# A change to a kernel

A Trainium2 kernel in raw Bass. Each change is traced through the code before it is run; then its result is given, and at the end why.

## The inputs

From the reference program:

~~~python
kernel_name = 'mk_decoder_preln_d2_seqx_r4_7cd703'
~~~

The reference program's inputs, by name, type and shape:

~~~text
x: float32 [16, 100, 256]
ctx_1024: float32 [16, 361, 256]
mask_BxSxS2_bk1: bool [16, 100, 361]
L0_attn_w_in: float32 [128, 256]
L0_attn_w_out: float32 [256, 128]
L0_attn_w_gate: float32 [256, 256]
L0_attn_b_gate: float32 [256]
L0_attn_log_decay: float32 [64]
L0_attn_frequency: float32 [64]
L0_attn_coupling: float32 [4, 16, 16]
L0_attn_w_mlp1: float32 [1024, 256]
L0_attn_b_mlp1: float32 [1024]
L0_attn_w_mlp2: float32 [256, 1024]
L0_attn_b_mlp2: float32 [256]
L0_attn_ln1_g: float32 [256]
L0_attn_ln1_b: float32 [256]
L0_attn_ln2_g: float32 [256]
L0_attn_ln2_b: float32 [256]
L0_xattn_Wq: float32 [256, 256]
L0_xattn_bq: float32 [256]
L0_xattn_Wk: float32 [256, 256]
L0_xattn_bk: float32 [256]
L0_xattn_Wv: float32 [256, 256]
L0_xattn_bv: float32 [256]
L0_xattn_Wo: float32 [256, 256]
L0_xattn_bo: float32 [256]
L0_ffn_group_centroids: float32 [8, 256]
L0_ffn_expert_centroids: float32 [32, 256]
L0_ffn_bias: float32 [32]
L0_ffn_wg: float32 [32, 256, 512]
L0_ffn_wu: float32 [32, 256, 512]
L0_ffn_wd: float32 [32, 512, 256]
L0_ffn_sg: float32 [256, 512]
L0_ffn_su: float32 [256, 512]
L0_ffn_sd: float32 [512, 256]
L1_attn_Wq: float32 [256, 256]
L1_attn_bq: float32 [256]
L1_attn_Wk: float32 [256, 256]
L1_attn_bk: float32 [256]
L1_attn_Wv: float32 [256, 256]
L1_attn_bv: float32 [256]
L1_attn_Wo: float32 [256, 256]
L1_attn_bo: float32 [256]
L1_xattn_Wq: float32 [256, 256]
L1_xattn_bq: float32 [256]
L1_xattn_Wk: float32 [256, 256]
L1_xattn_bk: float32 [256]
L1_xattn_Wv: float32 [256, 256]
L1_xattn_bv: float32 [256]
L1_xattn_Wo: float32 [256, 256]
L1_xattn_bo: float32 [256]
L1_ffn_gate_w: float32 [8, 256]
L1_ffn_gate_b: float32 [8]
L1_ffn_expert_bias: float32 [8]
L1_ffn_w1: float32 [8, 256, 1024]
L1_ffn_b1: float32 [8, 1024]
L1_ffn_w2: float32 [8, 1024, 256]
L1_ffn_b2: float32 [8, 256]
~~~

## The kernel

This version passes the check below. Parts that the changes do not touch are left out, as marked.

~~~python
from contextlib import contextmanager
import numpy as np
import concourse.bass as bass
from concourse import mybir
from concourse.alu_op_type import AluOpType as ALU
F32 = mybir.dt.float32
BF16 = mybir.dt.bfloat16
I32 = mybir.dt.int32
U32 = mybir.dt.uint32
U8 = mybir.dt.uint8
ACT = mybir.ActivationFunctionType
AX = mybir.AxisListType
P = 128
B, T, D = 16, 100, 256
G = 4
# ... lines 16 to 18 left out
H, DH = 16, 16
# ... lines 20 to 66 left out
BWIDTHS = [("ident_b", P), ("tile_diag", G * T), ("head_sel", H), ("before", T), ("ones_b", T)]
# ... lines 68 to 76 left out
SHIFT_ROW = 6 * DH
# ... lines 78 to 177 left out
    before = np.zeros((P, T), np.float32)
    before[:T] = (t[:, None] < t[None, :])
    c = {"ident_b": np.eye(P), "tile_diag": big.reshape(P, -1), "head_sel": head_sel,
         "before": before, "ones_b": np.ones((P, T))}
# ... lines 182 to 200 left out
        self.ins = ins
# ... lines 202 to 246 left out
    def sem(name):
        made.append(nc.alloc_semaphore(f"{label}_{name}"))
        return made[-1]
    def sbuf(name, shape, dt=F32):
        cm = nc.sbuf_tensor(f"{label}_{name}", shape, dt)
        cms.append(cm)
        return cm.__enter__()
# ... lines 254 to 277 left out
        NC_ = E0 + NGRP
# ... lines 279 to 369 left out
        v_norm = [sem(f"v_norm{k}") for k in range(3)]
        pe_xt = sem("pe_xt")
# ... lines 372 to 381 left out
        v_out = sem("v_out")
# ... lines 383 to 409 left out
        bank = [psum(f"bank{k}", [P, 512]) for k in range(8)]
# ... lines 411 to 413 left out
        def earlier(engine, semaphore, n, per=1):
            if not (isinstance(n, int) and n == 1):
                engine.wait_ge(semaphore, n * per - per)
        def wait_unit(engine, semaphore, n, u, back=0):
# ... lines 418 to 717 left out
def stage_queries(prog, layer):
# ... lines 719 to 723 left out
    NK = len(KINDS)
    STORED = (KD * len(Q_PARTS) * 16, KD * 16)
    with stage(nc, f"queries{layer}") as (sem, sbuf, psum):
        x_in, v_stat, g_rstd, v_norm = sem("x_in"), sem("v_stat"), sem("g_rstd"), sem("v_norm")
        v_link, v_apart = [sem(f"v_link{k}") for k in range(2)], sem("v_apart")
        pe_xt, a_xt, v_xt = sem("pe_xt"), sem("a_xt"), sem("v_xt")
# ... lines 730 to 749 left out
        bank = [psum(f"bank{k}", [P, 512]) for k in range(8)]
        def banks_of(kind, rot, m):
            return bank[(2 + 4 * kind + 2 * rot + m) % 8][:, 0:GT]
        def earlier(engine, semaphore, n, per=1):
# ... lines 754 to 924 left out
def stage_attention(prog, layer):
# ... lines 926 to 928 left out
    NK = (S2, T, S2)[layer]
    x_dram, out_dram = prog.x[(1, 3, 4)[layer]], prog.x[(2, 4, 5)[layer]]
    v_src = prog.xn_t if layer == 1 else prog.ins["ctx_t"]
    NKT = -(-NK // P)
    KEYS = [(k * P, min(P, NK - k * P)) for k in range(NKT)]
# ... lines 934 to 937 left out
    HB = min(512 // NK, 4)
    NU = H // (2 * HB)
    NQ = H // G
    NPU = NQ * NKT
    HH = H // 2
    at_unit = {-(-(u + 1) * (NPU - (NKT > 1)) // NU) - 1: u for u in range(NU)}
    if NKT > 1:
        LAST_AV, SHIFT_B, ROWS, TURN, OUT, SHIFT_A = 1, 2, 3, 5, 7, 9
        av_at = {3 * g + 4: g for g in range(NQ - 1)}
    else:
        LAST_AV, SHIFT_B, ROWS, TURN, OUT, SHIFT_A = 0, 0, 1, 2, 3, 3
        av_at = {g + 1: g for g in range(NQ - 1)}
    with stage(nc, f"attn{layer}") as (sem, sbuf, psum):
        def pair(label):
            return [sem(f"{label}{s}") for s in range(2)]
# ... lines 953 to 955 left out
        pe_score, v_max = pair("pe_score"), pair("v_max")
        v_split = [pair(f"v_split{h}_") for h in range(2)]
        pe_shift = [pair(f"pe_shift{h}_") for h in range(2)]
        a_shift = [pair(f"a_shift{h}_") for h in range(2)]
        pe_val, v_val = pair("pe_val"), pair("v_val")
# ... lines 961 to 963 left out
        pe_rows, v_rows, pe_turn, v_turn, pe_out, v_out = (
            pair(n) for n in ("pe_rows", "v_rows", "pe_turn", "v_turn", "pe_out", "v_out"))
# ... lines 966 to 977 left out
        val = [sbuf(f"val{s}", [P, NKT, H, 2 * DH]) for s in range(2)]
        prob = sbuf("prob", [P, 2, NKT, GT])
        nmax = [sbuf(f"nmax{s}", [T, H]) for s in range(2)]
        split = [[sbuf(f"split{h}_{s}", [T, 2, H], BF16) for s in range(2)] for h in range(2)]
# ... lines 982 to 989 left out
        ps_score = psum("ps_score", [P, 4, 512])
        ps_prob = [psum(f"ps_prob{k}", [P, 512]) for k in range(2)]
        ps_acc = psum("ps_acc", [P, 512])
        ps_misc = psum("ps_misc", [P, 512])
        ident, ident_b = prog.w("ident"), prog.c("ident_b")
# ... lines 995 to 1073 left out
                def score_unit(s, n, u, n_cur):
                    if u == 0 or u == NU // 2:
                        pe.wait_ge(half_in[2 * u // NU][s], n * (16 + 16 * len(K_PARTS)))
                    if u >= 2:
                        pe.wait_ge(v_max[s], n * NU - NU + u - 1)
                    elif n_cur is not None:
                        pe.wait_ge(v_val[1 - s], n_cur)
                    for j in range(2):
                        for hh in range(HB):
                            h = (u * 2 + j) * HB + hh
                            out = ps_score[0:WIDE_Q, (u % 2) * 2 + j, hh * NK:(hh + 1) * NK]
                            at_q, at_k = h % HH * T, h % HH * NK
                            ins = nc.tensor.matmul(out, q_sb[s][0:SHIFT_ROW, h // HH, at_q:at_q + WIDE_Q],
                                                   k_sb[s][0:SHIFT_ROW, h // HH, at_k:at_k + NK],
                                                   start=True, stop=True)
                    ins.then_inc(pe_score[s], 1)
                def values(s, n):
                    pe.wait_ge(src_in[s], n * 16)
                    for t, (at, rows_) in enumerate(KEYS):
                        if t % 2 == 0:
                            pe.wait_ge(v_max[s], n * NU - (1 if len(KEYS) > 2 and t < 2 else 0))
                        for k in range(KD):
                            ins = nc.tensor.matmul(ps_score[0:rows_, t, 0:D], src[s][:, k, at:at + rows_],
                                                   prog.w(f"{name}_wv", KD)[:, k, :], start=(k == 0), stop=(k == KD - 1))
                        ins.then_inc(pe_val[s], 1)
                def shift_rows(s, n, h):
                    pe.wait_ge(v_split[h][s], n)
                    nc.tensor.transpose(ps_misc[:].bitcast(BF16)[SHIFT_ROW:P, 0:T],
                                        split[h][s][:].rearrange("t a h -> t (a h)"), ident_b[0:T, 0:T]
                                        ).then_inc(pe_shift[h][s], 1)
# ... lines 1104 to 1203 left out
                def shift_rows(s, n, h):
                    act.wait_ge(pe_shift[h][s], n)
                    nc.scalar.copy(by_head(q_sb[s], h, T)[SHIFT_ROW:P],
                                   ps_misc[:].bitcast(BF16)[SHIFT_ROW:P, 0:T].unsqueeze(1).broadcast_to([32, HH, T])
                                   ).then_inc(a_shift[h][s], 1)
# ... lines 1209 to 1259 left out
                def split_shift(s, n, h):
                    here = nmax[s][:, h * HH:(h + 1) * HH]
                    ve.wait_ge(v_max[s], n * NU - NU + (h + 1) * NU // 2)
                    nc.vector.tensor_copy(split[h][s][:, 0, h * HH:(h + 1) * HH], here).then_inc(v_link[2 + h][s], 1)
                    ve.wait_ge(v_link[2 + h][s], n)
                    nc.vector.tensor_tensor(split[h][s][:, 1, h * HH:(h + 1) * HH], here,
                                            split[h][s][:, 0, h * HH:(h + 1) * HH], ALU.subtract
                                            ).then_inc(v_split[h][s], 1)
                def values(s, n):
                    for t, (_, rows_) in enumerate(KEYS):
                        ve.wait_ge(pe_val[s], n * NKT - (NKT - 1 - t))
                        ins = nc.vector.tensor_tensor(
                            val[s][0:rows_, t, :, 0:DH], ps_score[0:rows_, t, 0:D].rearrange("p (h d) -> p h d", h=H),
                            prog.w(f"{name}_bv_row")[0:rows_].rearrange("p (h d) -> p h d", h=H), ALU.add)
                    ins.then_inc(v_val[s], 1)
# ... lines 1275 to 1353 left out
def stage_self(prog):
    nc = prog.nc
    NQ = H // G
    HH = H // 2
    NU = NQ
# ... lines 1359 to 1370 left out
    SCORE_AT = {0: (0,), 1: (1, 2), 2: (3,)}
    AV_AT = {1: 0, 2: 1, 3: 2}
    LAST_AV, ROWS, TURN, OUT, SHIFT, VALUES = 0, 1, 2, 3, 3, 3
# ... lines 1374 to 1389 left out
    with stage(nc, "self") as (sem, sbuf, psum):
        def pair(label):
            return [sem(f"{label}{s}") for s in range(2)]
# ... lines 1393 to 1396 left out
        v_stats, v_mean, v_var, g_rstd, v_norm = (sem(n) for n in ("v_stats", "v_mean", "v_var", "g_rstd", "v_norm"))
# ... lines 1398 to 1404 left out
        g_base, pe_score, v_max, v_coarse, v_split, pe_shift, a_shift = (
            sem(n) for n in ("g_base", "pe_score", "v_max", "v_coarse", "v_split", "pe_shift", "a_shift"))
        pe_val, a_val, pe_prob, a_prob, pe_av, a_acc = (
            sem(n) for n in ("pe_val", "a_val", "pe_prob", "a_prob", "pe_av", "a_acc"))
        pe_rows, v_den, v_rows, pe_turn, a_turn, pe_out, v_out = (
# ... lines 1410 to 1434 left out
        val = [sbuf(f"val{s}", [P, H, 2 * DH]) for s in range(2)]
        prob = sbuf("prob", [P, 2, GT])
        nmax = [sbuf(f"nmax{s}", [T, H]) for s in range(2)]
        split = [sbuf(f"split{s}", [T, 2, H], BF16) for s in range(2)]
# ... lines 1439 to 1444 left out
        ps_score = [psum(f"ps_score{k}", [P, 512]) for k in range(2)]
        ps_prob = [psum(f"ps_prob{k}", [P, 512]) for k in range(2)]
        ps_acc = psum("ps_acc", [P, 512])
        ps_misc = psum("ps_misc", [P, 512])
        ring = [psum(f"ring{k}", [P, 512]) for k in range(2)]
        ident, ident_b = prog.w("ident"), prog.c("ident_b")
# ... lines 1451 to 1458 left out
        def here(b):
# ... lines 1460 to 1462 left out
        with nc.Block() as block:
# ... lines 1464 to 1511 left out
            def _(pe):
# ... lines 1513 to 1545 left out
                def score_unit(b, u):
# ... lines 1547 to 1561 left out
                def shift_rows(b):
                    pe.wait_ge(v_split, b + 1)
                    nc.tensor.transpose(ps_score[1][:].bitcast(BF16)[SHIFT_ROW:P, 0:T],
                                        split[b % 2][:].rearrange("t a h -> t (a h)"), ident_b[0:T, 0:T]
                                        ).then_inc(pe_shift, 1)
                def values(b):
                    pe.wait_ge(v_max, b * NU + NU - 1)
                    for k in range(KD):
                        ins = nc.tensor.matmul(ps_score[0][0:T, 0:D], xt[b // G % 2][:, k, b % G * T:(b % G + 1) * T],
                                               prog.w("s_wv", KD)[:, k, :], start=(k == 0), stop=(k == KD - 1))
                    ins.then_inc(pe_val, 1)
# ... lines 1573 to 1659 left out
            def _(act):
# ... lines 1661 to 1670 left out
                def shift_rows(b):
                    s, cols = here(b)
                    act.wait_ge(pe_shift, b + 1)
                    for h in range(2):
                        nc.scalar.copy(q_sb[s][SHIFT_ROW:P, h, :, cols],
                                       ps_score[1][:].bitcast(BF16)[SHIFT_ROW:P, 0:T].unsqueeze(1).broadcast_to([32, HH, T])
                                       ).then_inc(a_shift, 1)
                def values(b):
                    act.wait_ge(pe_val, b + 1)
                    nc.scalar.copy(val[b % 2][0:T, :, 0:DH], ps_score[0][0:T, 0:D].rearrange("p (h d) -> p h d", h=H)
                                   ).then_inc(a_val, 1)
# ... lines 1682 to 1744 left out
            def _(ve):
# ... lines 1746 to 1783 left out
                def score_unit(b, u):
                    ve.wait_ge(pe_score, b * NU + u + 1)
                    nc.vector.tensor_reduce(nmax[b % 2][:, u * G:(u + 1) * G],
                                            ps_score[u % 2][0:T, 0:GT].rearrange("p (h n) -> p h n", h=G), AX.X, ALU.max,
                                            negate=True).then_inc(v_max, 1)
                def split_shift(b):
                    ve.wait_ge(v_max, (b + 1) * NU)
                    nc.vector.tensor_copy(split[b % 2][:, 0, :], nmax[b % 2][:]).then_inc(v_coarse, 1)
                    ve.wait_ge(v_coarse, b + 1)
                    nc.vector.tensor_tensor(split[b % 2][:, 1, :], nmax[b % 2][:], split[b % 2][:, 0, :], ALU.subtract
                                            ).then_inc(v_split, 1)
                def to_rows(b):
                    ve.wait_ge(pe_rows, b + 1)
                    heads = ps_misc[0:T, :].rearrange("p (h d) -> p h d", h=H)
                    nc.vector.reciprocal(rden[:], heads[:, :, DH]).then_inc(v_den, 1)
# ... lines 1799 to 1801 left out
                def project(b):
                    ve.wait_ge(g_base, b + 1)
                    ve.wait_ge(pe_out, b + 1)
                    nc.vector.tensor_tensor(prog.x2[:, b, :], ps_misc[0:T, 0:D], base[b % 2][:], ALU.add
                                            ).then_inc(v_out, 1)
                    ve.wait_ge(v_out, b + 1)
# ... lines 1808 to 1814 left out
                def normalise4(b):
# ... lines 1816 to 1818 left out
                    nc.vector.tensor_scalar(xh4[:, b % G, :], prog.x2[:, b, :], mv4[:, b % 2, 0:1], rstd4[:, b % 2:b % 2 + 1],
                                            ALU.subtract, ALU.mult).then_inc(v_norm4, 1)
# ... lines 1821 to 1866 left out
            def _(g):
                def root(m):
                    g.wait_ge(v_var, m + 1)
                    if m > 0:
                        g.wait_ge(v_norm, G * m)
# ... lines 1872 to 1880 left out
                def set_base(b):
                    if b >= 2:
                        g.wait_ge(v_out, b - 1)
# ... lines 1884 to 1896 left out
def stage_cross_experts(prog):
    nc = prog.nc
    KEYS = [(at, min(P, S2 - at)) for at in range(0, S2, P)]
    NKT = len(KEYS)
    HH = H // 2
    NU = HH
    NQ = H // G
    NPU = NQ * NKT
# ... lines 1905 to 1914 stand in the diff
        for m in range(NG - 1):
            at = (b - (G * m + G + 1)) * NPU + k - LOGITS - 1
            if at in ROUTE_AT and ROUTE_AT.index(at) != POS_PART:
                return m, ROUTE_AT.index(at)
        return None
    def counted_group(b):
        return (b - (G + 3)) // G if b >= G + 3 and (b - (G + 3)) % G == 0 else None
    with stage(nc, "cross0") as (sem, sbuf, psum):
        def pair(label):
            return [sem(f"{label}{s}") for s in range(2)]
# ... lines 1925 to 1931 stand in the diff
            sem(n) for n in ("pe_rows", "v_den", "v_rows", "pe_turn", "a_turn", "pe_out", "v_out"))
        consts_set, heads_set = sem("consts_set"), sem("heads_set")
# ... lines 1934 to 1941 stand in the diff
        zero_set, zeroed, scattered = sem("zero_set"), sem("zeroed"), sem("scattered")
        pe_up, a_up, v_up, pe_down, v_shared, shared_stored = (
# ... lines 1944 to 1946 left out
        w_in = [pair(f"w_in{k}_") for k in range(3)]
        rows_in, pe_turned, v_turned = pair("rows_in"), pair("pe_turned"), pair("v_turned")
# ... lines 1949 to 1951 left out
        pe_sum, a_out, added = pair("pe_sum"), pair("a_out"), sem("added")
# ... lines 1953 to 1955 left out
        xin = [sbuf(f"xin{s}", [T, D]) for s in range(2)]
        base = [sbuf(f"base{s}", [T, D]) for s in range(2)]
# ... lines 1958 to 1964 stand in the diff
        turned = sbuf("turned", [P, KD, T])
        bias_wide = sbuf("bias_wide", [P, KD, T])
# ... lines 1967 to 1971 left out
        xf = sbuf("xf", [T, 2, D])
        sq = sbuf("sq", [T, D])
        length = sbuf("length", [T, 3, 2])
        sc = sbuf("sc", [T, G, NC_])
# ... lines 1976 to 2019 left out
        up = [home(prob_flat, s * NUP * CAP, [NUP, CAP]) for s in range(2)]
        ps_score = psum("ps_score", [P, 4, 512])
# ... lines 2022 to 2028 stand in the diff
        LOGIT_COLS, POS_COLS = 256, 384
        def by_head(tile, h, n):
            return tile[:, h, 0:HH * n].rearrange("p (h n) -> p h n", h=HH)
        def earlier(engine, semaphore, n, per=1):
# ... lines 2033 to 2036 left out
        with nc.Block() as block:
            @block.sync
            def _(sp):
# ... lines 2040 to 2052 left out
                def store_rows(c):
                    sp.wait_ge(v_norm, c + 1)
                    sp.dma_start(prog.ln_rows[c * T:(c + 1) * T], xf[:, c % 2, :]).then_inc(rows_stored[c % 2], 16)
# ... lines 2056 to 2069 left out
                for b in range(B):
                    if b + 2 < B:
                        sp.wait_ge(pe_val, NKT * (b + 1))
# ... lines 2073 to 2075 left out
                        sp.wait_ge(pe_prob, NPU * b + NPU // 2)
# ... lines 2077 to 2079 left out
                    if b + 2 < B:
                        sp.wait_ge(pe_prob, NPU * (b + 1))
# ... lines 2082 to 2087 left out
                sp.wait_ge(pe_prob, NPU * (B - 1))
# ... lines 2089 to 2110 left out
            def _(pe):
                def score_unit(b, u):
                    s, h2 = b % 2, u * 2 // NU
                    if u % (NU // 2) == 0:
# ... lines 2115 to 2122 stand in the diff
                        ins = nc.tensor.matmul(ps_score[:, (u % 2) * 2 + j, 0:S2],
                                               q_sb[s][0:SHIFT_ROW, h2, at_q:at_q + P],
                                               k_sb[s][0:SHIFT_ROW, h2, at_k:at_k + S2], start=True, stop=True)
                    ins.then_inc(pe_score, 1)
                def values(b):
                    s = b % 2
                    pe.wait_ge(src_in[s], 16 * (b // 2 + 1))
                    for t, (at, rows_) in enumerate(KEYS):
                        if t == 0:
                            pe.wait_ge(v_max, NU * b + NU - 1)
                        if t == 2:
                            pe.wait_ge(v_max, NU * b + NU)
                        for k in range(KD):
# ... lines 2136 to 2151 stand in the diff
                        h = q4 * G + j
                        at_q, at_k = h % HH * T, h % HH * S2 + at
                        ins = nc.tensor.matmul(ps_prob[k % 2][:, j * T:(j + 1) * T],
# ... lines 2155 to 2157 left out
                def weigh_values(b, q4):
                    if q4 == 0:
                        pe.wait_ge(a_val, NKT * (b + 1))
                        if b > 0:
                            pe.wait_ge(a_acc, b)
                    for t, (_, rows_) in enumerate(KEYS):
                        pe.wait_ge(a_prob, b * NPU + q4 * NKT + t + 1)
                        for j in range(G):
                            ins = nc.tensor.matmul(ps_acc[32 * j:32 * j + 32, q4 * T:(q4 + 1) * T],
                                                   val[b % 2][0:rows_, t, q4 * G + j, :],
                                                   prob[0:rows_, q4 % 2, t, j * T:(j + 1) * T],
                                                   start=(t == 0), stop=(t == NKT - 1))
# ... lines 2170 to 2175 stand in the diff
                def turn(b):
                    pe.wait_ge(v_rows, b + 1)
                    for k in range(KD):
                        ins = nc.tensor.transpose(ps_misc[:, k * T:(k + 1) * T],
# ... lines 2180 to 2188 left out
                def turn_normal(c, bank):
                    pe.wait_ge(v_norm, c + 1)
                    for k in range(KD):
                        ins = nc.tensor.transpose(bank[:, k * T:(k + 1) * T], xf[:, c % 2, k * P:(k + 1) * P],
                                                  ident[0:T, 0:T])
                    ins.then_inc(pe_xt, 1)
                def logits(c, bank):
                    pe.wait_ge(a_xt, c + 1)
                    for k in range(KD):
                        ins = nc.tensor.matmul(bank[0:T, LOGIT_COLS:LOGIT_COLS + NC_],
                                               prog.xt2[:, k, c * T:(c + 1) * T], prog.cent_t[:, k, :],
                                               start=(k == 0), stop=(k == KD - 1))
                    ins.then_inc(pe_logits, 1)
                def positions(m, bank):
                    pe.wait_ge(v_hot, m + 1)
                    for j in range(G):
                        out = bank[0:T, POS_COLS + j * E0:POS_COLS + (j + 1) * E0]
                        nc.tensor.matmul(out, prog.c("before")[0:T, :], any_hot[:, j, :], start=True, stop=False)
                        for before in range(j):
                            nc.tensor.matmul(out, prog.c("ones_b")[0:T, :], any_hot[:, before, :],
                                             start=False, stop=False)
                        ins = nc.tensor.matmul(out, prog.c("ones_b")[0:T, :], prior[:], start=False, stop=True)
                    ins.then_inc(pe_pos, 1)
# ... lines 2212 to 2235 left out
                for k in range(KD):
                    ins = nc.tensor.matmul(ps_misc[0:T, 0:D], bias_wide[:, k, :], prog.w("x0_wo", KD)[:, k, :],
                                           start=(k == 0), stop=(k == KD - 1))
                ins.then_inc(pe_bias, 1)
# ... lines 2240 to 2265 stand in the diff
                        if k == OUT and b > 0:
# ... lines 2267 to 2295 stand in the diff
                shared_up(0, 3)
                turn_normal(last, ps_acc)
                shared_down(0, 0)
                logits(last, ps_acc)
# ... lines 2300 to 2306 stand in the diff
                for u in range(NUP):
                    shared_up(2, u)
# ... lines 2309 to 2360 left out
            def _(act):
                def exp(b, k):
                    q4, t = k // NKT, k % NKT
                    rows_ = KEYS[t][1]
                    act.wait_ge(pe_prob, b * NPU + k + 1)
                    if t == 0 and b * NQ + q4 >= 2:
                        act.wait_ge(pe_av, b * NQ + q4 - 1)
                    nc.scalar.activation(prob[0:rows_, q4 % 2, t, :], ps_prob[k % 2][0:rows_, 0:GT], ACT.Exp,
                                         scale=DH ** -0.5).then_inc(a_prob, 1)
# ... lines 2370 to 2380 stand in the diff
                def turn_normal(c, bank):
                    act.wait_ge(pe_xt, c + 1)
# ... lines 2383 to 2392 stand in the diff
                        act.wait_ge(v_rows_put, m)
                    nc.scalar.activation(gates[:], gap[:], ACT.Exp).then_inc(a_exp, 1)
                def shared_up(m, u):
# ... lines 2396 to 2398 left out
                    nc.scalar.activation(prog.act2[:, u, :], ps_score[:, (u % 2) * 2, 0:GT], ACT.Silu).then_inc(a_up, 1)
                for s in range(2):
                    for h in range(2):
                        nc.scalar.copy(by_head(k_sb[s], h, S2)[SHIFT_ROW:P],
                                       prog.c("head_sel")[SHIFT_ROW:P, h * HH:(h + 1) * HH].unsqueeze(2)
# ... lines 2404 to 2435 stand in the diff
                soften(NG - 1)
                shared_up(1, 3)
# ... lines 2438 to 2440 left out
                def expert(e):
# ... lines 2442 to 2453 left out
                    for t in range(2):
                        nc.scalar.activation(ye[s][:, t, :], ps_sum[s][0:HALF, t, :], ACT.Identity,
                                             scale=weight[:, 2 * e + t:2 * e + t + 1]).then_inc(a_out[s], 1)
# ... lines 2457 to 2459 left out
            def _(ve):
# ... lines 2461 to 2466 left out
                def score_unit(b, u):
                    ve.wait_ge(pe_score, b * NU + u + 1)
# ... lines 2469 to 2483 stand in the diff
                    nc.vector.reciprocal(rden[:], heads[:, :, DH]).then_inc(v_den, 1)
                    ve.wait_ge(v_den, b + 1)
                    nc.vector.tensor_tensor(rows[:], heads[:, :, 0:DH], rden[:].unsqueeze(2).broadcast_to([T, H, DH]),
                                            ALU.mult).then_inc(v_rows, 1)
                def project(b):
                    ve.wait_ge(g_base, b + 1)
                    ve.wait_ge(pe_out, b + 1)
                    nc.vector.tensor_tensor(prog.x2[:, b, :], ps_misc[0:T, 0:D], base[b % 2][:], ALU.add
                                            ).then_inc(v_out, 1)
                    ve.wait_ge(v_out, b + 1)
# ... lines 2494 to 2499 left out
                                            ).then_inc(v_var, 1)
                def normalise(c):
# ... lines 2502 to 2523 stand in the diff
                    elif part == 1:
                        chained()
                        for j in range(G):
                            ins = nc.vector.max_index(gidx[:, j, :], gtop[:, j, :], sc[:, j, E0:NC_])
                        link(nc.vector.tensor_tensor(
                            es[:], sc[:, :, 0:E0], prog.w("f0_bias_row")[0:T].unsqueeze(1).broadcast_to([T, G, E0]),
# ... lines 2530 to 2558 left out
                    elif part == 6:
# ... lines 2560 to 2565 left out
                        nc.vector.tensor_tensor(gap[:], etop[:, :, 0:TOPK],
                                                etop[:, :, 0:1].broadcast_to([T, G, TOPK]), ALU.subtract).then_inc(v_gap, 1)
# ... lines 2568 to 2584 left out
                    elif part == POS_PART:
                        ve.wait_ge(pe_pos, m + 1)
                        nc.vector.tensor_tensor(
                            prod[:], hot[:],
                            bank[0:T, POS_COLS:POS_COLS + G * E0].rearrange("p (g e) -> p g e", g=G).unsqueeze(2)
                            .broadcast_to([T, G, TOPK, E0]), ALU.mult).then_inc(v_pos, 1)
# ... lines 2591 to 2593 left out
                    elif part == 11:
                        ve.wait_ge(v_hot, m + 1)
                        link(nc.vector.tensor_reduce(prior_add[:], any_hot[:].rearrange("p g e -> p e g"), AX.X, ALU.add))
                        ve.wait_ge(v_pos, m + 1)
# ... lines 2598 to 2630 left out
                def shared_out(m):
                    ve.wait_ge(pe_down, m + 1)
                    for h in range(2):
                        here = prog.x2[:, m * G + 2 * h:m * G + 2 * h + 2, :]
# ... lines 2635 to 2643 left out
                for s in range(2):
                    nc.vector.memset(q_sb[s][0:SHIFT_ROW, :, HH * T:], 0.0)
# ... lines 2646 to 2653 stand in the diff
                ins.then_inc(consts_set, 1)
                ve.wait_ge(pe_bias, 1)
                nc.vector.tensor_tensor(bias_sum[:], ps_misc[0:T, 0:D], prog.w("x0_bo_row")[0:T], ALU.add
                                        ).then_inc(v_bias, 1)
                ve.wait_ge(consts_set, 1)
                for u in range(NU):
# ... lines 2660 to 2697 stand in the diff
                gated(1, 0)
                for part in range(6, 8):
                    route(NG - 1, part, None)
                gated(1, 1)
                route(NG - 1, HOT_PART, None)
# ... lines 2703 to 2718 left out
                nc.vector.tensor_copy(weight[:], ps_misc[0:HALF, 2 * E0:4 * E0]).then_inc(v_tokens, 1)
# ... lines 2720 to 2739 left out
            def _(g):
                def set_base(b):
                    if b >= 2:
                        g.wait_ge(v_out, b - 1)
# ... lines 2744 to 2746 left out
                def root(c):
                    g.wait_ge(v_var, c + 1)
                    if c >= 2:
                        g.wait_ge(v_norm, c - 1)
                    nc.gpsimd.tensor_tensor(rstd[:, c % 2:c % 2 + 1], var[:, c % 2:c % 2 + 1], prog.half_neg[0:T, 0:1],
# ... lines 2752 to 2760 stand in the diff
                    nc.gpsimd.tensor_scalar(length[:, 2, c % 2:c % 2 + 1], length[:, 1, c % 2:c % 2 + 1], 1e12, None,
                                            ALU.min).then_inc(g_inverse, 1)
                    g.wait_ge(g_inverse, c + 1)
# ... lines 2764 to 2816 left out
def stage_route1(prog):
    nc = prog.nc
    x_dram = prog.x[5]
    with stage(nc, "route1") as (sem, sbuf, psum):
        x_in, v_stat, g_rstd, v_norm = sem("x_in"), sem("v_stat"), sem("g_rstd"), sem("v_norm")
        v_link = [sem(f"v_link{k}") for k in range(7)]
        v_apart, v_count, v_front = sem("v_apart"), sem("v_count"), [sem(f"v_front{k}") for k in range(2)]
        pe_xt, a_xt, v_xt, pe_logits = sem("pe_xt"), sem("a_xt"), sem("v_xt"), sem("pe_logits")
# ... lines 2825 to 2832 left out
        xf = sbuf("xf", [T, G, D])
        kept = sbuf("kept", [T, B, D])
        xt = sbuf("xt", [P, KD, GT])
        logits = sbuf("logits", [T, G, E1])
# ... lines 2837 to 2853 left out
        bank = [psum(f"bank{k}", [P, 512]) for k in range(4)]
        def earlier(engine, semaphore, n, per=1):
# ... lines 2856 to 3021 left out
def stage_experts1(prog):
# ... lines 3023 to 3026 left out
    with stage(nc, "experts1") as (sem, sbuf, psum):
        def pair(label):
            return [sem(f"{label}{s}") for s in range(2)]
        w1_in, b1_in, w2_in, b2_in = pair("w1_in"), pair("b1_in"), pair("w2_in"), pair("b2_in")
        rows_in, pe_xt, v_xt = pair("rows_in"), pair("pe_xt"), pair("v_xt")
        pe_h = [pair(f"pe_h{q}_") for q in range(2)]
        a_h = [pair(f"a_h{q}_") for q in range(2)]
        pe_down, v_out, stored = pair("pe_down"), pair("v_out"), pair("stored")
# ... lines 3035 to 3045 left out
        def earlier(engine, semaphore, n, per=1):
# ... lines 3047 to 3158 left out
def stage_combine1(prog):
    nc = prog.nc
    with stage(nc, "combine1") as (sem, sbuf, psum):
        x_in, got_in = ([sem(f"{n}{k}") for k in range(NG)] for n in ("x_in", "got_in"))
        v_out, stored = sem("v_out"), sem("stored")
        got = sbuf("got", [T, B, D])
        acc = sbuf("acc", [T, B, D])
        with nc.Block() as block:
            @block.sync
            def _(sp):
                for k in range(NG):
                    here = slice(k * G, (k + 1) * G)
                    sp.dma_start(acc[:, here], prog.x[5][here].rearrange("g t d -> t g d")).then_inc(x_in[k], 16)
                for k in range(NG):
                    here = slice(k * G, (k + 1) * G)
# ... lines 3174 to 3182 left out
            def _(ve):
                for k in range(NG):
                    here = slice(k * G, (k + 1) * G)
# ... lines 3186 to 3205 left out
    ins = {name[3:]: nc.dram_tensor(name, a.shape, mybir.dt.from_np(a.dtype), kind="ExternalInput").ap()
           for name, a in arrays.items()}
# ... lines 3208 to 3211 left out
~~~

## The check

Each version is built for the chip and then run in the instruction-level simulator with its race detector on. The run must end, and the outputs must be finite and agree with the reference within bounds. A version can fail by a data race, a semaphore race, a deadlock, NaN or inf, wrong values, a read of memory that it has not written, or a refusal by the build. The simulator fills memory that was never written with NaN and refuses most reads of bytes that still belong to an earlier tile.

## Change 1, to the kernel above

~~~diff
--- before.py
+++ after.py
@@ -1905,10 +1905,10 @@
     NC_ = E0 + NGRP
     Q_WIDE = -(-((HH - 1) * T + P) // 32) * 32
     K_WIDE = -(-((HH - 1) * S2 + NKT * P) // 32) * 32
-    SCORE_AT = {1: 0, 2: 1, 4: 2, 5: 3, 6: 4, 8: 5, 9: 6, 10: 7}
+    SCORE_AT = {0: 0, 1: 1, 2: 2, 4: 3, 5: 4, 6: 5, 7: 6, 8: 7}
     AV_AT = {4: 0, 7: 1, 10: 2}
-    LAST_AV, SHIFT_B, ROWS, TURN, OUT, SHIFT_A = 1, 2, 3, 5, 7, 9
-    STATS, NORMAL, LOGITS, SOFTEN = 8, 11, 1, 8
+    LAST_AV, SHIFT_B, SCALED, ROWS, TURN, OUT, SHIFT, VALUES = 1, 0, 2, 3, 5, 7, 10, 11
+    STATS, NORMAL, TURN_NORMAL, LOGITS, SOFTEN = 8, 10, 11, 1, 8
     ROUTE_AT = (0, 2, 4, 6, 8, 10, 12, 14, 16, 20, 23, 25, 27, 29, 31, 33)
     HOT_PART, POS_PART = 8, 10
     def route_part(b, k):
@@ -1925,7 +1925,7 @@
         half_in = [pair(f"half_in{h}_") for h in range(2)]
         src_in, x_in = pair("src_in"), pair("x_in")
         g_base, pe_score, v_max = sem("g_base"), sem("pe_score"), sem("v_max")
-        v_coarse, v_split, pe_shift, a_shift = (pair(n) for n in ("v_coarse", "v_split", "pe_shift", "a_shift"))
+        v_coarse, v_split, pe_shift, a_shift = (sem(n) for n in ("v_coarse", "v_split", "pe_shift", "a_shift"))
         pe_val, a_val, pe_prob, a_prob, pe_av, a_acc = (
             sem(n) for n in ("pe_val", "a_val", "pe_prob", "a_prob", "pe_av", "a_acc"))
         pe_rows, v_den, v_rows, pe_turn, a_turn, pe_out, v_out = (
@@ -1934,8 +1934,8 @@
         v_bias_wide, pe_bias, v_bias = sem("v_bias_wide"), sem("pe_bias"), sem("v_bias")
         v_stats, v_mean, v_var, g_rstd, v_norm = (
             sem(n) for n in ("v_stats", "v_mean", "v_var", "g_rstd", "v_norm"))
-        v_square, g_length, g_inverse = sem("v_square"), sem("g_length"), sem("g_inverse")
-        pe_xt, a_xt, pe_logits, v_scaled = sem("pe_xt"), sem("a_xt"), sem("pe_logits"), sem("v_scaled")
+        a_square, g_length, g_inverse = sem("a_square"), sem("g_length"), sem("g_inverse")
+        pe_xt, a_xt, pe_logits, a_scaled = sem("pe_xt"), sem("a_xt"), sem("pe_logits"), sem("a_scaled")
         rows_stored = pair("rows_stored")
         v_chain, v_gap, a_exp, v_hot, pe_pos, v_pos, v_rows_put = (
             sem(n) for n in ("v_chain", "v_gap", "a_exp", "v_hot", "pe_pos", "v_pos", "v_rows_put"))
@@ -1958,7 +1958,7 @@
         val = [sbuf(f"val{s}", [P, NKT, H, 2 * DH]) for s in range(2)]
         prob = sbuf("prob", [P, 2, NKT, GT])
         nmax = [sbuf(f"nmax{s}", [T, H]) for s in range(2)]
-        split = [[sbuf(f"split{h}_{s}", [T, 2, H], BF16) for s in range(2)] for h in range(2)]
+        split = [sbuf(f"split{s}", [T, 2, H], BF16) for s in range(2)]
         acc = sbuf("acc", [P, GT])
         rden = sbuf("rden", [T, H])
         rows = sbuf("rows", [T, H, DH])
@@ -2022,7 +2022,6 @@
         ps_prob = [psum(f"ps_prob{k}", [P, 512]) for k in range(2)]
         ps_acc = psum("ps_acc", [P, 512])
         ps_misc = psum("ps_misc", [P, 512])
-        spare_bank = ps_score[:, 3, :]
         ps_pre = [ps_score[:, m, :].rearrange("p (a n) -> p a n", a=2) for m in range(NUP)]
         ps_sum = [ps_prob[s][:].rearrange("p (t d) -> p t d", t=2) for s in range(2)]
         ident, ident_b = prog.w("ident"), prog.c("ident_b")
@@ -2115,8 +2114,11 @@
                         pe.wait_ge(half_in[h2][s], (16 + 16 * len(K_PARTS)) * (b // 2 + 1))
                     if u >= 2:
                         pe.wait_ge(v_max, b * NU + u - 1)
+                    elif b > 0 and u == 0:
+                        pe.wait_ge(a_val, NKT * b - 1)
                     elif b > 0:
                         pe.wait_ge(a_val, NKT * b)
+                        pe.wait_ge(a_shift, 2 * b)
                     for j in range(2):
                         h = 2 * u + j
                         at_q, at_k = h % HH * T, h % HH * S2
@@ -2136,16 +2138,16 @@
                             ins = nc.tensor.matmul(ps_score[0:rows_, t, 0:D], src[s][:, k, at:at + rows_],
                                                    prog.w("x0_wv", KD)[:, k, :], start=(k == 0), stop=(k == KD - 1))
                         ins.then_inc(pe_val, 1)
-                def shift_rows(b, h):
-                    pe.wait_ge(v_split[h], b + 1)
-                    nc.tensor.transpose(ps_misc[:].bitcast(BF16)[SHIFT_ROW:P, 0:T],
-                                        split[h][b % 2][:].rearrange("t a h -> t (a h)"), ident_b[0:T, 0:T]
-                                        ).then_inc(pe_shift[h], 1)
+                def shift_rows(b):
+                    pe.wait_ge(v_split, b + 1)
+                    nc.tensor.transpose(ps_score[:, 3, :].bitcast(BF16)[SHIFT_ROW:P, 0:T],
+                                        split[b % 2][:].rearrange("t a h -> t (a h)"), ident_b[0:T, 0:T]
+                                        ).then_inc(pe_shift, 1)
                 def prob_unit(b, k):
                     s, q4, t = b % 2, k // NKT, k % NKT
                     at, done = KEYS[t][0], b * NPU + k
                     if k % (NPU // 2) == 0:
-                        pe.wait_ge(a_shift[2 * k // NPU], b + 1)
+                        pe.wait_ge(a_shift, 2 * b + 2 * k // NPU + 1)
                     if done >= 2:
                         pe.wait_ge(a_prob, done - 1)
                     for j in range(G):
@@ -2170,6 +2172,10 @@
                     ins.then_inc(pe_av, 1)
                 def to_rows(b):
                     pe.wait_ge(a_acc, b + 1)
+                    if b > 0:
+                        pe.wait_ge(a_scaled, b)
+                    if counted_group(b + 1) is not None:
+                        pe.wait_ge(v_pos, counted_group(b + 1) + 1)
                     for q4 in range(NQ):
                         ins = nc.tensor.transpose(ps_misc[0:T, q4 * P:(q4 + 1) * P], acc[:, q4 * T:(q4 + 1) * T], ident)
                     ins.then_inc(pe_rows, 1)
@@ -2240,26 +2246,22 @@
                 pe.wait_ge(consts_set, 1)
                 for u in range(NU):
                     score_unit(0, u)
+                shift_rows(0)
+                values(0)
                 pe.wait_ge(v_bias, 1)
-                shift_rows(0, 0)
-                values(0)
                 pe.wait_ge(heads_set, 4)
                 for b in range(B):
                     for k in range(NPU):
                         prob_unit(b, k)
-                        if k == LOGITS and b >= 2:
-                            logits(b - 2, spare_bank)
-                            if counted_group(b) is not None:
-                                positions(counted_group(b), spare_bank)
                         if k == LAST_AV and b > 0:
                             weigh_values(b - 1, NQ - 1)
+                        if k == LOGITS and b >= 2:
+                            logits(b - 2, ps_misc)
+                            if counted_group(b) is not None:
+                                positions(counted_group(b), ps_misc)
                         if k in AV_AT:
                             weigh_values(b, AV_AT[k])
-                        if k == SHIFT_B:
-                            pe.wait_ge(a_shift[0], b + 1)
-                            shift_rows(b, 1)
                         if k == ROWS and b > 0:
-                            pe.wait_ge(a_shift[1], b + 1)
                             to_rows(b - 1)
                         if k == TURN and b > 0:
                             turn(b - 1)
@@ -2267,29 +2269,19 @@
                             project(b - 1)
                         if b + 1 < B:
                             if k in SCORE_AT:
-                                if SCORE_AT[k] == 1 and b >= 2:
-                                    pe.wait_ge(v_scaled, b - 1)
-                                    if counted_group(b) is not None:
-                                        pe.wait_ge(v_pos, counted_group(b) + 1)
                                 score_unit(b + 1, SCORE_AT[k])
-                            if k == SHIFT_A:
-                                if b > 0:
-                                    pe.wait_ge(v_out, b)
-                                else:
-                                    pe.wait_ge(a_shift[1], 1)
-                                shift_rows(b + 1, 0)
-                    if b + 1 < B:
-                        values(b + 1)
-                    if b > 0:
-                        turn_normal(b - 1, spare_bank)
+                            if k == SHIFT:
+                                shift_rows(b + 1)
+                            if k == VALUES:
+                                values(b + 1)
+                        if k == TURN_NORMAL and b > 0:
+                            turn_normal(b - 1, ps_misc)
                 last = B - 1
                 weigh_values(last, NQ - 1)
+                logits(last - 1, ps_misc)
                 shared_up(0, 0)
-                pe.wait_ge(v_out, last)
                 to_rows(last)
-                logits(last - 1, spare_bank)
                 turn(last)
-                pe.wait_ge(v_scaled, last)
                 shared_up(0, 1)
                 project(last)
                 shared_up(0, 2)
@@ -2300,7 +2292,7 @@
                 shared_down(0, 1)
                 for u in range(NUP):
                     shared_up(1, u)
-                pe.wait_ge(v_scaled, last + 1)
+                pe.wait_ge(a_scaled, last + 1)
                 positions(NG - 1, ps_acc)
                 for h in range(2):
                     shared_down(1, h)
@@ -2370,11 +2362,11 @@
                 def keep_acc(b):
                     act.wait_ge(pe_av, NQ * (b + 1))
                     nc.scalar.copy(acc[:], ps_acc[:, 0:GT]).then_inc(a_acc, 1)
-                def values(b):
-                    for t, (_, rows_) in enumerate(KEYS):
-                        act.wait_ge(pe_val, NKT * b + t + 1)
-                        nc.scalar.copy(val[b % 2][0:rows_, t, :, 0:DH],
-                                       ps_score[0:rows_, t, 0:D].rearrange("p (h d) -> p h d", h=H)).then_inc(a_val, 1)
+                def values(b, t):
+                    rows_ = KEYS[t][1]
+                    act.wait_ge(pe_val, NKT * b + t + 1)
+                    nc.scalar.copy(val[b % 2][0:rows_, t, :, 0:DH],
+                                   ps_score[0:rows_, t, 0:D].rearrange("p (h d) -> p h d", h=H)).then_inc(a_val, 1)
                 def turn(b):
                     act.wait_ge(pe_turn, b + 1)
                     nc.scalar.copy(turned[:].rearrange("p k t -> p (k t)"), ps_misc[:, 0:KD * T]).then_inc(a_turn, 1)
@@ -2383,10 +2375,21 @@
                     nc.scalar.copy(prog.xt2[:, :, c * T:(c + 1) * T],
                                    bank[:, 0:KD * T].rearrange("p (k t) -> p k t", k=KD)).then_inc(a_xt, 1)
                 def shift_rows(b, h):
-                    act.wait_ge(pe_shift[h], b + 1)
+                    act.wait_ge(pe_shift, b + 1)
                     nc.scalar.copy(by_head(q_sb[b % 2], h, T)[SHIFT_ROW:P],
-                                   ps_misc[:].bitcast(BF16)[SHIFT_ROW:P, 0:T].unsqueeze(1).broadcast_to([32, HH, T])
-                                   ).then_inc(a_shift[h], 1)
+                                   ps_score[:, 3, :].bitcast(BF16)[SHIFT_ROW:P, 0:T].unsqueeze(1).broadcast_to([32, HH, T])
+                                   ).then_inc(a_shift, 1)
+                def squares(c):
+                    act.wait_ge(v_norm, c + 1)
+                    if c > 0:
+                        act.wait_ge(a_square, c)
+                    nc.scalar.activation(sq[:], xf[:, c % 2, :], ACT.Square, accum_out=length[:, 0, c % 2:c % 2 + 1]
+                                         ).then_inc(a_square, 1)
+                def scaled(c, bank):
+                    act.wait_ge(g_inverse, c + 1)
+                    act.wait_ge(pe_logits, c + 1)
+                    nc.scalar.activation(sc[:, c % G, :], bank[0:T, LOGIT_COLS:LOGIT_COLS + NC_], ACT.Copy,
+                                         scale=length[:, 2, c % 2:c % 2 + 1]).then_inc(a_scaled, 1)
                 def soften(m):
                     act.wait_ge(v_gap, m + 1)
                     if m > 0:
@@ -2404,32 +2407,43 @@
                                        .broadcast_to([32, HH, S2])).then_inc(heads_set, 1)
                 act.wait_ge(consts_set, 1)
                 shift_rows(0, 0)
-                values(0)
+                for t in range(NKT - 1):
+                    values(0, t)
                 for b in range(B):
                     for k in range(NPU):
                         exp(b, k)
                         if k == SHIFT_B:
                             shift_rows(b, 1)
-                        if k == SHIFT_A and b + 1 < B:
-                            shift_rows(b + 1, 0)
+                            values(b, NKT - 1)
+                            if b >= 2:
+                                turn_normal(b - 2, ps_misc)
                         if k == LAST_AV and b > 0:
                             keep_acc(b - 1)
+                        if k == SCALED and b >= 2:
+                            scaled(b - 2, ps_misc)
                         if k == TURN and b > 0:
                             turn(b - 1)
                         if k == SOFTEN and b + 1 < B and counted_group(b + 1) is not None:
                             soften(counted_group(b + 1))
-                    if b + 1 < B:
-                        values(b + 1)
-                    if b > 0:
-                        turn_normal(b - 1, spare_bank)
+                        if k == SHIFT and b + 1 < B:
+                            shift_rows(b + 1, 0)
+                        if k == VALUES and b + 1 < B:
+                            for t in range(NKT - 1):
+                                values(b + 1, t)
+                        if k == VALUES and b > 0:
+                            squares(b - 1)
                 last = B - 1
+                turn_normal(last - 1, ps_misc)
                 keep_acc(last)
+                scaled(last - 1, ps_misc)
                 shared_up(0, 0)
                 turn(last)
                 shared_up(0, 1)
                 shared_up(0, 2)
+                squares(last)
                 turn_normal(last, ps_acc)
                 shared_up(0, 3)
+                scaled(last, ps_acc)
                 shared_up(1, 0)
                 shared_up(1, 1)
                 shared_up(1, 2)
@@ -2469,15 +2483,14 @@
                     nc.vector.tensor_reduce(nmax[b % 2][:, 2 * u:2 * u + 2],
                                             ps_score[0:T, (u % 2) * 2:(u % 2) * 2 + 2, 0:S2], AX.X, ALU.max, negate=True
                                             ).then_inc(v_max, 1)
-                    if (u + 1) % (NU // 2) == 0:
-                        split_shift(b, (u + 1) * 2 // NU - 1)
-                def split_shift(b, h):
-                    here, into = nmax[b % 2][:, h * HH:(h + 1) * HH], split[h][b % 2]
-                    ve.wait_ge(v_max, b * NU + (h + 1) * NU // 2)
-                    nc.vector.tensor_copy(into[:, 0, h * HH:(h + 1) * HH], here).then_inc(v_coarse[h], 1)
-                    ve.wait_ge(v_coarse[h], b + 1)
-                    nc.vector.tensor_tensor(into[:, 1, h * HH:(h + 1) * HH], here, into[:, 0, h * HH:(h + 1) * HH],
-                                            ALU.subtract).then_inc(v_split[h], 1)
+                    if u + 1 == NU:
+                        split_shift(b)
+                def split_shift(b):
+                    ve.wait_ge(v_max, (b + 1) * NU)
+                    nc.vector.tensor_copy(split[b % 2][:, 0, :], nmax[b % 2][:]).then_inc(v_coarse, 1)
+                    ve.wait_ge(v_coarse, b + 1)
+                    nc.vector.tensor_tensor(split[b % 2][:, 1, :], nmax[b % 2][:], split[b % 2][:, 0, :], ALU.subtract
+                                            ).then_inc(v_split, 1)
                 def to_rows(b):
                     ve.wait_ge(pe_rows, b + 1)
                     heads = ps_misc[0:T, :].rearrange("p (h d) -> p h d", h=H)
@@ -2502,22 +2515,14 @@
                     ve.wait_ge(g_rstd, c + 1)
                     if c >= 2:
                         ve.wait_ge(pe_xt, c - 1)
+                        ve.wait_ge(a_square, c - 1)
                         ve.wait_ge(rows_stored[c % 2], c // 2 * 16)
                     nc.vector.tensor_scalar(xf[:, c % 2, :], prog.x2[:, c, :], mv[:, c % 2, 0:1], rstd[:, c % 2:c % 2 + 1],
                                             ALU.subtract, ALU.mult).then_inc(v_norm, 1)
-                def squares(c):
-                    ve.wait_ge(v_norm, c + 1)
-                    nc.vector.tensor_tensor_reduce(sq[:], xf[:, c % 2, :], xf[:, c % 2, :], 1.0, 0.0, ALU.mult,
-                                                   ALU.add, length[:, 0, c % 2:c % 2 + 1]).then_inc(v_square, 1)
-                def scaled(c, bank):
-                    ve.wait_ge(g_inverse, c + 1)
-                    ve.wait_ge(pe_logits, c + 1)
-                    nc.vector.tensor_scalar(sc[:, c % G, :], bank[0:T, LOGIT_COLS:LOGIT_COLS + NC_],
-                                            length[:, 2, c % 2:c % 2 + 1], None, ALU.mult).then_inc(v_scaled, 1)
                 def route(m, part, bank):
                     per_group = "p g (n e) -> p (g n) e"
                     if part == 0:
-                        ve.wait_ge(v_scaled, G * (m + 1))
+                        ve.wait_ge(a_scaled, G * (m + 1))
                         for j in range(G):
                             ins = nc.vector.max(gtop[:, j, :], sc[:, j, E0:NC_])
                         link(ins)
@@ -2646,8 +2651,6 @@
                     nc.vector.memset(k_sb[s][:, :, HH * S2:], 0.0)
                     nc.vector.memset(val[s][:, :, :, DH:DH + 1], 1.0)
                     nc.vector.memset(val[s][:, :, :, DH + 1:], 0.0)
-                    for h in range(2):
-                        ins = nc.vector.memset(split[h][s][:], 0.0)
                 link(nc.vector.tensor_copy(choice[:, :, 0].rearrange("p (b k) -> p b k", b=B),
                                            prog.w("tok_id")[0:T].unsqueeze(2).broadcast_to([T, B, TOPK])))
                 ins = nc.vector.memset(length[:], 0.0)
@@ -2660,38 +2663,30 @@
                     score_unit(0, u)
                 for b in range(B):
                     for k in range(NPU):
+                        if k == SCALED and b >= 2 and counted_group(b) is not None:
+                            ve.wait_ge(a_scaled, b - 1)
+                            route(counted_group(b), POS_PART, ps_misc)
                         if k == ROWS and b > 0:
                             to_rows(b - 1)
-                        if k == LOGITS and b >= 2:
-                            if counted_group(b) is not None:
-                                ve.wait_ge(pe_pos, counted_group(b) + 1)
-                            scaled(b - 2, spare_bank)
-                            if counted_group(b) is not None:
-                                route(counted_group(b), POS_PART, spare_bank)
                         if k == OUT and b > 0:
                             project(b - 1)
+                        if b + 1 < B and k in SCORE_AT:
+                            score_unit(b + 1, SCORE_AT[k])
                         if k == STATS and b > 0:
                             moments(b - 1)
-                        if b + 1 < B:
-                            if k in SCORE_AT:
-                                score_unit(b + 1, SCORE_AT[k])
                         if k == NORMAL and b > 0:
                             normalise(b - 1)
-                            squares(b - 1)
                         if route_part(b, k) is not None:
                             route(*route_part(b, k), None)
                 last = B - 1
                 to_rows(last)
                 gated(0, 0)
-                scaled(last - 1, spare_bank)
                 project(last)
                 moments(last)
                 gated(0, 1)
                 normalise(last)
-                squares(last)
                 gated(0, 2)
                 gated(0, 3)
-                scaled(last, ps_acc)
                 for part in range(6):
                     route(NG - 1, part, None)
                 shared_out(0)
@@ -2752,9 +2747,9 @@
                                             ALU.pow).then_inc(g_rstd, 1)
                     g.wait_ge(g_rstd, c + 1)
                 def inverse_length(c):
-                    g.wait_ge(v_square, c + 1)
+                    g.wait_ge(a_square, c + 1)
                     if c >= 2:
-                        g.wait_ge(v_scaled, c - 1)
+                        g.wait_ge(a_scaled, c - 1)
                     nc.gpsimd.tensor_tensor(length[:, 1, c % 2:c % 2 + 1], length[:, 0, c % 2:c % 2 + 1],
                                             prog.half_neg[0:T, 0:1], ALU.pow).then_inc(g_length, 1)
                     g.wait_ge(g_length, c + 1)
~~~

### Trace

1. The hunks in order.
- Schedule: `SCORE_AT` moves to k=0..8. New `SCALED`=2, `SHIFT`=10, `VALUES`=11, `TURN_NORMAL`=11; `SHIFT_B`=0, `NORMAL`=10.
- Semaphores: `v_coarse`, `v_split`, `pe_shift`, `a_shift` become single. `v_square`/`v_scaled` become `a_square`/`a_scaled`.
- `split` becomes one buffer per slot, and `spare_bank` goes.
- PE: waits in `score_unit`, a whole-width `shift_rows` into `ps_score` bank 3, and new waits in `to_rows`. Logits, positions and `turn_normal` move to `ps_misc`; prologue and tail change.
- ACT: `values` is split by t, `squares` and `scaled` arrive, and the order is new.
- DVE: one split per b, an `a_square` wait in `normalise`, `squares`/`scaled` removed, the split memset removed, and the position read moved to k=2.
- GpSimd: waits renamed.

2. Constants. `AV_AT` 4, 7, 10 with `NQ`=4 fits NKT=3, NPU=12, NU=8. Even score units use banks 0,1 and odd units banks 2,3. `values` uses banks 0,1,2; the transposed split uses bank 3. On ACT, b's `a_val` increments come at (b-1, k=11) twice and at (b, k=0) once. The `a_shift` increments come at (b-1, k=10) and (b, k=0).

3. Can `score_unit(b+1,0)` at k=0 overwrite values still unread? It waits `a_val >= NKT*(b+1)-1`. For b=0 that is 2: tiles 0 and 1 are read, and it writes only banks 0,1. Unit 1 waits `a_val >= 3` and `a_shift >= 2`, covering banks 2,3. For b=14 the values are 44, then 45 and 30. ACT supplies the last of them just after `exp(b,0)`, whose `prob_unit(b,0)` is already issued, so no cycle forms.

4. Does bank 3 hold unread scores when the transpose lands? `pe.wait_ge(v_split, b + 1)` follows `ve.wait_ge(v_max, (b + 1) * NU)`, so all eight reductions are done. `values` t=0 waits for 7 reductions, which frees banks 0,1, and t=2 waits for 8. Both sit at k=10/11, after DVE's unit 7 at k=8.

5. Split contents. Formerly each half needed a zeroed other half. Now `split[b % 2][:, 0, :]` and `[:, 1, :]` are written at full width before `v_split`, so the lost memset leaves no unwritten bytes. `ins` for `consts_set` is still the later `memset(length[:], 0.0)`. Rewriting split for b+2 comes after `pe_score` of b+2, later on PE than the transpose of b. The skill page on TensorE says MATMULs complete in program order, and a transpose is a MATMUL, so that closes.

6. `a_shift` counts. `2 * b + 2 * k // NPU + 1` gives 2b+1 at k=0 and 2b+2 at k=6. At b=15 these are 31 and 32, and ACT makes 32. Each half of `q_sb` is in place before its prob units.

7. `ps_misc` through one iteration b>=2.
- `turn_normal(b-2)` was written at (b-1, k=11), after `v_norm` >= b-1, which follows the DVE `project` read of `ps_misc`.
- ACT copies it at (b, k=0). PE `logits(b-2)` at k=1 waits `a_xt`.
- ACT `scaled(b-2)` reads columns from 256 at k=2.
- `to_rows(b-1)` at k=3 waits `a_scaled >= b-1`, which is exactly `scaled(b-2)`.

8. The suspicious place: at b=7, 11, 15 PE runs `positions` right after `logits`, into the same bank. ACT `scaled` waits only `pe_logits` and `g_inverse`, and the old `pe_pos` wait before scaling is gone. Is that a bank conflict? ACT reaches `scaled` at k=2 only after `exp(b,2)`, which waits `pe_prob >= b*NPU+3`. The `prob_unit(b,2)` behind that count follows the k=1 positions on PE. Since MATMULs complete in order, positions are finished, and this closes.

9. DVE's position read at k=2 waits `a_scaled >= b-1`, so it does not overlap ACT's read, and `route` waits `pe_pos`. `to_rows(b-1)` calls `counted_group(b)` and waits `v_pos`; at b=7 that is 1. `positions(0)` needs `v_hot` 1: HOT part offset 16 falls at b=6, k=6, one iteration earlier. No cycle.

10. `length` and `sq` across engines. ACT `squares(c)` at (c+1, k=11) overwrites the slot GpSimd read for c-2. ACT had earlier run `scaled(c-1)` behind `g_inverse >= c`, which implies that read. GpSimd waits `a_scaled >= c-1` before rewriting the inverse. `sq` waits `a_square >= c`. `normalise` waits both `pe_xt` and `a_square` c-1 before reusing `xf`. Initial zeroing is ordered by `consts_set`.

11. `sc` is now written by ACT and read by DVE. `scaled(4)` at b=6 replaces slot 0. Parts 0 to 3 of group 0 run at b=5, k=2,4,6,8, before `normalise(4)` at k=10. The chain `v_norm`, `a_square`, `g_inverse` carries that to `scaled(4)`. The printed `sc` reads are in parts 0 and 1. Parts 4 and 5 would lie outside the chain; their bodies are left out, and no `sc` read by them is printed.

12. `val` slot reuse. ACT writes `val[(b+1)%2]` at (b, k=11); its last reader is `weigh_values(b-1,3)` at k=1, and `keep_acc(b-1)` waits for that. `weigh_values(b,0)` at k=4 waits all three `a_val`.

13. Prologue. `shift_rows(0)` and `values(0)` precede the `v_bias` wait but use `ps_score`, not `ps_misc`. The first new `ps_misc` write is `to_rows(0)` at b=1, after that wait.

14. Tail.
- ACT: `turn_normal(14)`, `keep_acc(15)`, `scaled(14)`. PE: weigh, `logits(14)`, `shared_up(0,0)`, `to_rows(15)` waiting `a_scaled` 15. `counted_group(16)` is None.
- `squares(15)` waits `v_norm` 16 after ACT has served `shared_up(0,0)` to `(0,2)` and `turn`. DVE's project, moments, `gated(0,1)` and normalise need nothing later.
- PE `turn_normal(15, ps_acc)` precedes `shared_down(0,0)`. ACT copies it, serves `shared_up(0,3)`, and waits for logits in `scaled(15)`. The down step needs at most `gated(0,3)`, already fed. DVE route part 0 then waits `a_scaled` 16, and PE waits 16 before positions in `ps_acc`. No cycle is visible.

15. Operands. ACT may read PSUM and write SBUF. A per-partition `scale` and an accumulator output are ACTIVATE features per the Trainium skill on ScalarE. `ACT.Copy` with a pointer scale is the less familiar form; `ACT.Identity` already takes one here. The skill mentions special Copy operand handling without forbidding a pointer scale. The bf16 transpose writes 100 contiguous elements, an even count from an aligned start, as the PSUM page requires.

16. Weighing: no printed line yields a fault. The riskiest new access is ACT's `scaled` read of `ps_misc` beside PE `positions`, closed by `act.wait_ge(pe_prob, b * NPU + k + 1)` in `exp(b,2)`. What remains is whether unprinted route parts read `sc`, and the Copy form. The forecast is a pass.

Verdict before the run: it passes the check (chance of passing: 81 in 100).

### Result

The version passed the check. It also gave the right result on a Trainium2 chip.

## Why change 1 passed

A near version failed with a data race:

~~~text
PsumBankConflict: PSUM bank conflict (core 0): Activation READ(cross0_ps_misc) and the earlier DVE READ(cross0_ps_misc) both use PSUM bank 7, partitions 0-31, and nothing orders them: the earlier instruction is DVE instruction #553 and engine Activation is only synchronized with DVE instructions through #548.
Prior Instruction I-8592 : DVE TensorTensor wait:S[cross0_pe_pos]>=1 out=[dt.float32@cross0_prod_set:[[512, 100], [1, 512]]] in=[dt.float32@cross0_hot_set:[[512, 100], [1, 512]], dt.float32@cross0_ps_misc_set+384:[[512, 100], [32, 4], [0, 4], [1, 32]]] op=AluOpType.mult  update:S[cross0_v_pos]++1
[cut]
~~~

From that version to this one:

~~~diff
--- before.py
+++ after.py
@@ -2443,6 +2443,6 @@
                 squares(last)
                 turn_normal(last, ps_acc)
+                shared_up(0, 3)
                 scaled(last, ps_acc)
-                shared_up(0, 3)
                 shared_up(1, 0)
                 shared_up(1, 1)
@@ -2665,4 +2665,5 @@
                     for k in range(NPU):
                         if k == SCALED and b >= 2 and counted_group(b) is not None:
+                            ve.wait_ge(a_scaled, b - 1)
                             route(counted_group(b), POS_PART, ps_misc)
                         if k == ROWS and b > 0:
~~~

The weakest place is `ps_misc` at k=`SCALED`, b = 7, 11, 15. ACT's `scaled(b - 2, ps_misc)` reads columns from 256 while DVE's `POS_PART` reads columns from 384, in one bank. Disjoint columns do not help: the Trainium skill's PSUM page states that two different engines on one bank and quadrant collide, reads against reads included.

`ve.wait_ge(a_scaled, b - 1)` keeps it right. At b=7 it asks for 6, the count after `scaled(5)`, so DVE reads only once ACT has finished. Afterwards PE's `to_rows(b - 1)` waits for `v_pos`, so ACT's next `ps_misc` read, `turn(b - 1)`, is behind DVE's.

The near version lacked that wait. Its DVE read waited only for `S[cross0_pe_pos]>=1`, which is group 0, b=7, while `scaled` waits for `g_inverse` and `pe_logits`; neither orders the two. The message reports just this: DVE instruction #553 reading `cross0_ps_misc_set+384`, an Activation read of bank 7, and Activation synchronized with DVE only through #548. The printed part does not identify the Activation instruction; `scaled(5, ps_misc)` is the likely one. The other overlap, PE's `positions` under ACT's read, is held off by `exp(b, 2)` waiting for a `prob_unit` issued after `positions`.

The trace in hindsight. The forecast was right. Step 9 decided it: "DVE's position read at k=2 waits `a_scaled >= b-1`, so it does not overlap ACT's read", the very line whose absence gave the near version's conflict. Step 16 ranked PE `positions` against ACT `scaled` as riskier; step 8 closes that pair soundly. Step 14 rested on left-out bodies for what `shared_down` needs, and step 11 on unprinted route parts 4 and 5. The pass settles that the run ends and that the build takes `ACT.Copy` with a per-partition scale; the correct chip result supports that form there too. It shows no race reported for the unprinted route parts.

To carry over. When a read of a shared PSUM bank moves from one engine to another, check that a wait orders it against every remaining reader of that bank, even where both only read and their columns are disjoint.
